# A change to a kernel

A Trainium2 kernel in raw Bass. Each change is traced through the code before it is run; then its result is given, and at the end why.

## The inputs

From the reference program:

~~~python
kernel_name = 'mk_gnn_resnorm_d4_gnn_r16_31a1ea'
~~~

The reference program's inputs, by name, type and shape:

~~~text
x: float32 [3125, 64]
src: int32 [103125]
dst: int32 [103125]
edge_attr_16: float32 [103125, 16]
edge_type_16: int32 [103125]
edge_type_4: int32 [103125]
edge_weight1: float32 [103125, 1]
L0_gnn_We: float32 [16, 64]
L0_gnn_be: float32 [64]
L0_gnn_W1: float32 [64, 64]
L0_gnn_b1: float32 [64]
L0_gnn_W2: float32 [64, 64]
L0_gnn_b2: float32 [64]
L1_gnn_We1: float32 [64, 128]
L1_gnn_as_e1: float32 [8, 16]
L1_gnn_ad_e1: float32 [8, 16]
L1_gnn_b_e1: float32 [128]
L1_gnn_bn1_g: float32 [128]
L1_gnn_bn1_b: float32 [128]
L1_gnn_We2: float32 [128, 256]
L1_gnn_as_e2: float32 [8, 32]
L1_gnn_ad_e2: float32 [8, 32]
L1_gnn_b_e2: float32 [32]
L1_gnn_Wd1: float32 [32, 128]
L1_gnn_as_d1: float32 [8, 16]
L1_gnn_ad_d1: float32 [8, 16]
L1_gnn_b_d1: float32 [128]
L1_gnn_bn2_g: float32 [128]
L1_gnn_bn2_b: float32 [128]
L1_gnn_Wd2: float32 [128, 512]
L1_gnn_as_d2: float32 [8, 64]
L1_gnn_ad_d2: float32 [8, 64]
L1_gnn_b_d2: float32 [64]
L2_gnn_W: float32 [4, 64, 64]
L2_gnn_b: float32 [4, 64]
L2_gnn_w_ih: float32 [192, 64]
L2_gnn_w_hh: float32 [192, 64]
L2_gnn_b_ih: float32 [192]
L2_gnn_b_hh: float32 [192]
L3_gnn_weight: float32 [16, 64, 64]
~~~

## The kernel

This version passes the check below. Parts that the changes do not touch are left out, as marked.

~~~python
from contextlib import ExitStack
import concourse.bass as bass
from concourse import mybir
ALU = mybir.AluOpType
ACT = mybir.ActivationFunctionType
AX = mybir.AxisListType.X
F32 = mybir.dt.float32
I32 = mybir.dt.int32
BF16 = mybir.dt.bfloat16
N, E, D = 3125, 103125, 64
NB = 25
NP = NB * 128
# ... lines 13 to 41 left out
def build(nc, I, out):
    with ExitStack() as ctx:
# ... lines 44 to 53 left out
        ps = [ctx.enter_context(nc.psum_tensor(f"ps{i}", [128, 512], F32)) for i in range(8)]
# ... lines 55 to 585 left out
        def sync_weights(kin, C, W_in, as_in, ad_in):
            HC = 8 * C
# ... lines 588 to 675 left out
        tile_mm, tile_oh, tile_out = sig("gat_tile_mm"), sig("gat_tile_oh"), sig("gat_tile_out")
# ... lines 677 to 723 left out
                v.tensor_tensor_scan(out=nrow, data0=onec[0:1, 0:1].to_broadcast([1, SPL]), data1=frs, initial=-1.0,
                                     op0=ALU.mult, op1=ALU.add).then_inc(*V.one())
            elif gi == 5:
                v.tensor_tensor(out=frs[:, 0:SPL - 1], in0=frs[:, 0:SPL - 1], in1=grs[:, 1:SPL],
                                op=ALU.add).then_inc(*V.one())
            elif gi == 7:
                v.wait_ge(*V.now())
                v.tensor_copy(winS[:, 0:NS], nrow[:, 0:SW].rearrange("o (b c) -> o b c", c=128)[:, :, 0]).then_inc(*V.one())
                v.tensor_scalar(grs, frs, -BIG, None, ALU.mult).then_inc(*V.one())
                mark["slot_first"] = V.now()
            elif gi == 24:
                v.wait_ge(rel_in.sem, 32)
                v.tensor_tensor(out=relS[:, 0:NS], in0=relS[:, 0:NS], in1=first_s, op=ALU.subtract).then_inc(*V.one())
        KT = 2 * KG
        odd_row = [ACC[:, 2 * SPL + 128 * KT * j:2 * SPL + 128 * KT * (j + 1)] for j in range(2)]
        o_k = 2 * SPL + 256 * KT
        odd_key, odd_low = ACC[:, o_k:o_k + NT], ACC[:, o_k + 2 * NT:o_k + 3 * NT].bitcast(I32)
        odd_type, odd_mul = ACC[:, o_k + NT:o_k + 2 * NT].bitcast(I32), ACC[:, o_k + 3 * NT:o_k + 3 * NT + NT // 2]
        odd_unit = ps[7][:, 256:512]
        odd_type_in, odd_in = dsig("odd_types_in"), [dsig("odd_keys0_in"), dsig("odd_keys1_in")]
        def sync_odd_keys(j):
            if j == 0:
                s.dma_start(odd_type, I["et4T"][:, :]).then_inc(*odd_type_in.one())
            if j >= 2:
                s.wait_ge(*mark["odd", j - 2])
            n = min(KT, NT - KT * j)
            row = key_d.rearrange("p j -> (p j)")[128 * KT * j:128 * (KT * j + n)]
            s.dma_start(odd_row[j % 2][:, 0:128 * n], row.partition_broadcast(128)).then_inc(*odd_in[j % 2].one())
        def vector_odd_keys():
            v.memset(odd_unit, 1.0).then_inc(*V.one())
            v.tensor_scalar(odd_low, dstT[:, :], 511, None, ALU.bitwise_and).then_inc(*V.one())
            v.wait_ge(odd_type_in.sem, 16)
            v.scalar_tensor_tensor(out=odd_key, in0=srcT[:, :], scalar=4.0, in1=odd_type, op0=ALU.mult,
                                   op1=ALU.add).then_inc(*V.one())
            v.wait_ge(*V.now())
            v.scalar_tensor_tensor(out=odd_key, in0=odd_low, scalar=12800.0, in1=odd_key, op0=ALU.mult,
                                   op1=ALU.add).then_inc(*V.one())
            v.wait_ge(*V.now())
        def vector_odd_counts(gi):
            j, (c0, n) = gi // 2, GR[gi]
            if gi % 2 == 0:
                v.wait_ge(odd_in[j % 2].sem, 16 * (j // 2 + 1))
            for c in range(c0 + 1, c0 + n, 2):
                row = odd_row[j % 2][:, 128 * (c - 1 - KT * j):128 * (c + 1 - KT * j)]
                count = v.scalar_tensor_tensor(out=row, in0=row, scalar=odd_key[:, c:c + 1], in1=odd_unit, op0=ALU.is_equal,
                                               op1=ALU.mult, accum_out=odd_mul[:, c // 2:c // 2 + 1])
            count.then_inc(*V.one())
            mark["odd", j] = V.now()
            if gi == NGR - 1:
                v.wait_ge(*V.now())
                v.tensor_copy(cval[:, 1::2], odd_mul).then_inc(*odd_ready.one())
        def vector_pair_slots(gi):
            b = gi - 10
            if gi == 8:
                v.wait_ge(*V.now())
                v.scalar_tensor_tensor(out=passed[:, 0:128], in0=ident[:, :], scalar=1.0, in1=iota[:, :], op0=ALU.mult,
                                       op1=ALU.mult, accum_out=pidx).then_inc(*V.one())
            elif gi == 9:
                v.wait_ge(pair_in.sem, 16)
                v.wait_ge(pair_nos.sem, 1)
                v.tensor_tensor(out=pair_s, in0=pair_dst[:, ::2], in1=pair_no, op=ALU.add).then_inc(*V.one())
            elif 0 <= b < NS2:
                for less, least, sums in ((0, pidx, upto), (1, onec[:, 0:1], upto0)):
                    v.wait_ge(*V.now())
                    v.scalar_tensor_tensor(out=passed[:, 1:], in0=pair_s[:, 1:], scalar=float(less - 128 * b), in1=least.to_broadcast(
                        [128, NT // 2 - 1]), op0=ALU.add, op1=ALU.is_le, accum_out=sums[:, b:b + 1]).then_inc(*V.one())
            elif b == NS2:
                v.wait_ge(*V.now())
                v.scalar_tensor_tensor(out=win2, in0=iota[0:1, 0:NS2], scalar=128.0, in1=upto0[0:1, :], op0=ALU.mult,
                                       op1=ALU.subtract).then_inc(*V.one())
                v.tensor_tensor(out=rel2, in0=upto0, in1=upto, op=ALU.subtract).then_inc(*V.one())
                v.wait_ge(*V.now())
                v.tensor_scalar(rel2, rel2, pidx, None, ALU.add).then_inc(*V.one())
        PLANES = {16: (72, 2, 64), 32: (100, 3, 64), 64: (106, 5, 96)}
        BK = (0, 1, 2, 3, 5, 6, 7)
        STORES = ((0, 8), (8, 8), (16, 8), (24, 1))
        def gat(name, kin, C, dst, following, bn):
            HC = 8 * C
            RW = HC + 8
            M, NPL, MX = PLANES[C]
# ... lines 804 to 810 stand in the diff
            av, dv = wl[:, 512:512 + HC], wl[:, 1024:1024 + HC]
            ht = dram(name + "_h", (NP, RW))
            dtb = dram(name + "_d", (NP, 8))
            hb = arena[:, 0:NB * RW].rearrange("p (b f) -> p b f", f=RW)
            pr = arena[0:kin, NB * RW:NB * RW + HC]
            wa = arena[0:kin, NB * RW + HC:NB * RW + HC + 16]
            CB = 512 // HC
            chunks = [(b0, min(CB, NB - b0)) for b0 in range(0, NB, CB)]
            sco = ps[4][:, 0:16 * NB].rearrange("p (b k) -> p b k", k=16)
            ini = small[:, 96:152].rearrange("p (j h) -> p j h", h=8)
            iniT = small[:, 152:208]
            ini_d = dram(name + "_ini", (896, 8))
            sdt_d = edge_d.rearrange("(e q) h -> e (q h)", e=128)
            layer = "abcd".index(name)
            p0, p1 = EARLY + GAP * layer, NT - GAP - LATE
            tm0, to0, tq0 = tile_mm.sent, tile_oh.sent, tile_out.sent
            pk0, et0, mx0, lg0, pb0, wr0 = (x.sent for x in (packed, eT, mxT, logit, prob, wready))
            sc_0, sd_0, tn0, to_0, hot0, smm0, sad0 = (
                x.sent for x in (scale_mm, scaled, turned, turn_out, slot_hot, slot_mm, slot_add))
            g0 = [x.sent for x in gat_g]
            l0 = [x.sent for x in lists_g]
            d0_, sc0, b0_ = (x.sent for x in (gat_d, gat_sc, gat_b))
            weights = gat_w.now()
            ii0, io0, ib0, tab0 = ini_in.sent, ini_out.sent, ini_back.sent, tab.sent
            def sync_table():
                if layer == 0:
                    sync_slot_map()
                s.wait_ge(*mark["scores"])
                s.dma_start(dtb.rearrange("(b p) h -> p b h", p=128), sdn[:, :, :]).then_inc(*gat_d.one())
                s.wait_ge(*mark["row_s"])
                for b0, n in STORES:
                    for i, (c0, m) in enumerate(chunks):
                        if c0 < b0 + n and c0 + m > b0:
                            s.wait_ge(*mark["row_h", i])
                    s.dma_start(ht[128 * b0:128 * (b0 + n), :].rearrange("(b p) f -> p b f", p=128),
                                hb[:, b0:b0 + n, :]).then_inc(*tab.one())
                s.wait_ge(ini_in.sem, ii0 + 16 * 7)
                s.dma_start(ini_d.rearrange("(j p) h -> p j h", p=128), ini).then_inc(*ini_out.one())
                s.wait_ge(*ini_out.now())
                s.dma_start(fw[0:56, :], ini_d.rearrange("(g k) h -> g (k h)", k=KG)).then_inc(*ini_back.one())
            def vector_table():
                v.wait_ge(*weights)
                v.wait_ge(*V.now())
                for k, vec in ((0, av), (1, dv)):
                    v.wait_ge(*V.now())
                    v.tensor_tensor(out=pr, in0=w, in1=vec[0:kin, :], op=ALU.mult).then_inc(*V.one())
                    v.wait_ge(*V.now())
                    v.tensor_reduce(out=wa[:, 8 * k:8 * k + 8], in_=pr.rearrange("p (h c) -> p h c", h=8),
                                    axis=AX, op=ALU.add).then_inc(*V.one())
                mark["wa"] = V.now()
                v.wait_ge(*t2v.next())
                v.tensor_copy(sdn[:, :, :], sco[:, :, 8:16]).then_inc(*V.one())
                mark["scores"] = V.now()
                v.tensor_copy(hb[:, :, 0:8], sco[:, :, 0:8]).then_inc(*V.one())
                mark["row_s"] = V.now()
                for i, (b0, n) in enumerate(chunks):
                    if i % 2:
                        v.wait_ge(*t2v.next())
                        v.tensor_copy(hb[:, b0:b0 + n, 8:RW],
                                      ps[BK[i % 7]][:, 0:n * HC].rearrange("p (b f) -> p b f", f=HC)).then_inc(*V.one())
                        mark["row_h", i] = V.now()
                v.memset(ACC[:, 0:NPL * SPL], 0.0).then_inc(*V.one())
                mark["sums_zero"] = V.now()
                v.wait_ge(tab.sem, tab0 + 16 * len(STORES))
                if RS > RW + 8:
                    v.memset(gbr[:, :, RW:RS], 0.0).then_inc(*V.one())
                v.wait_ge(*t2v.next())
                v.tensor_copy(iniT, ps[4][:, 448:504]).then_inc(*V.one())
                v.tensor_copy(count, iota[:, :]).then_inc(*V.one())
                v.wait_ge(*V.now())
            def scalar_table():
                for i, (b0, n) in enumerate(chunks):
                    if i % 2 == 0:
                        a.wait_ge(*t2a.next())
                        a.activation(hb[:, b0:b0 + n, 8:RW],
                                     ps[BK[i % 7]][:, 0:n * HC].rearrange("p (b f) -> p b f", f=HC),
                                     ACT.Copy).then_inc(*A.one())
                        mark["row_h", i] = A.now()
            def tensor_table():
                t.wait_ge(*weights)
# ... lines 891 to 922 left out
            RT = 32 if C == 64 else 48
            OHT = 24 if C == 64 else 32
# ... lines 925 to 936 left out
            def set_of(tile):
                return tile // S + 1
# ... lines 939 to 952 left out
                    v.wait_ge(tile_mm.sem, tm0 + set_of(c - OHT + 7))
                v.tensor_tensor(out=ohr[:, k:k + n, :], in0=count.unsqueeze(1).to_broadcast([128, n, 128]),
                                in1=rel[:, c:c + n].unsqueeze(2).to_broadcast([128, n, 128]),
                                op=ALU.is_equal).then_inc(*tile_oh.one())
            def vector_edge_scores(gi):
                b, (c, n) = gi % 2, GR[gi]
                k = c % RT
                v.wait_ge(gat_g[gi % 3].sem, g0[gi % 3] + 16 * sum(GR[x][1] for x in range(gi % 3, gi + 1, 3)))
                v.tensor_copy(sc[:, b, 0:8 * n].rearrange("p (k h) -> p k h", h=8),
                              gbr[:, k:k + n, 0:8]).then_inc(*packed.one())
            def vector_edge_logits(gi):
                b, (c, n) = gi % 2, GR[gi]
                r = 8 * n
                e, sg = et[0:r, b, :], seg[0:r, gi % 4, :]
                v.wait_ge(*lists_of(gi))
                v.wait_ge(eT.sem, et0 + gi + 1)
                v.tensor_tensor_scan(out=e, data0=sg[:, 0:128], data1=dR[0:r, :], initial=iniT[0:r, gi:gi + 1],
                                     op0=ALU.add, op1=ALU.max).then_inc(*V.one())
                v.wait_ge(*V.now())
                v.tensor_tensor(out=e, in0=e, in1=eR[0:r, :], op=ALU.add).then_inc(*V.one())
                v.wait_ge(*V.now())
                v.scalar_tensor_tensor(out=e, in0=e, scalar=0.2, in1=e, op0=ALU.mult, op1=ALU.max).then_inc(*V.one())
                v.wait_ge(*V.now())
                v.tensor_tensor_scan(out=fw[0:r, :], data0=sg[:, 0:128], data1=e, initial=-BIG, op0=ALU.add,
                                     op1=ALU.max).then_inc(*V.one())
                v.wait_ge(*V.now())
                v.tensor_tensor_scan(out=rv(ml[0:r, :]), data0=rv(sg[:, 1:129]), data1=rv(fw[0:r, :]), initial=-BIG,
                                     op0=ALU.add, op1=ALU.max).then_inc(*V.one())
                v.wait_ge(*V.now())
                v.tensor_tensor(out=e, in0=e, in1=ml[0:r, :], op=ALU.subtract).then_inc(*logit.one())
            def vector_edge_weights(gi):
                b, (c, n) = gi % 2, GR[gi]
                rows = gbr[:, c % RT:c % RT + n, :]
                v.wait_ge(mxT.sem, mx0 + gi + 1)
                wk = wp[:, 0:8 * n].rearrange("p (k h) -> p k h", h=8)
                v.tensor_tensor(out=wk, in0=pC[:, 0:8 * n].rearrange("p (k h) -> p k h", h=8),
                                in1=wsT[:, c:c + n].unsqueeze(2).to_broadcast([128, n, 8]), op=ALU.mult).then_inc(*V.one())
                v.tensor_tensor(out=rows[:, :, mxc:mxc + 8],
                                in0=mC[:, 0:8 * n].rearrange("p (k h) -> p k h", h=8),
                                in1=endT[:, c:c + n].unsqueeze(2).to_broadcast([128, n, 8]), op=ALU.mult)
                v.wait_ge(*V.now())
                v.tensor_copy(rows[:, :, 0:8], wk)
                for c1, m in halves(gi):
                    j = c1 - c
                    for q in range(j, j + m, PIECE):
                        n_ = min(PIECE, j + m - q)
                        gv = rows[:, q:q + n_, 8:RW].rearrange("p k (h c) -> p k h c", h=8)
                        product = v.tensor_tensor(out=gv, in0=gv,
                                                  in1=wk[:, q:q + n_, :].unsqueeze(3).to_broadcast([128, n_, 8, C]),
                                                  op=ALU.mult)
                    product.then_inc(*wready.one())
            def vector_edge_prepare(gi):
                hs = halves(gi)
                vector_edge_scores(gi)
                if layer < 3:
                    vector_edge_onehot(*hs[0])
                vector_edge_logits(gi)
                for half in hs[0 if layer == 3 else 1:]:
                    vector_edge_onehot(*half)
            def vector_pass():
                vector_edge_prepare(0)
                if layer == 2:
                    vector_odd_keys()
                for gi in range(NGR):
                    vector_edge_weights(gi)
                    if gi + 1 < NGR:
                        vector_edge_prepare(gi + 1)
                    if layer == 0:
                        vector_slot_map(gi)
                        vector_pair_slots(gi)
                    if layer == 2:
                        vector_odd_counts(gi)
            def scalar_exp(gi):
                b, (c, n) = gi % 2, GR[gi]
                e = et[0:8 * n, b, :]
                a.wait_ge(logit.sem, lg0 + gi + 1)
                a.activation(e, e, ACT.Exp).then_inc(*prob.one())
            def planes(tile):
                st, k = tile // S, tile % S
                if C == 16:
# ... lines 1033 to 1039 stand in the diff
                    a.wait_ge(tile_mm.sem, tm0 + set_of(tile))
                    if tile:
                        a.wait_ge(tile_out.sem, tq0 + set_of(tile) - 1)
                else:
                    a.wait_ge(*A.now())
                win = A5[0:M, :, tile:SPL]
                pl = planes(tile)
                if C == 64:
                    a.activation(win[:, 0:4, bass.ds(reg, 128)], pl[0].rearrange("p (i c) -> p i c", c=128),
                                 ACT.Copy)
                    a.activation(win[:, 4, bass.ds(reg, 128)], pl[1], ACT.Copy).then_inc(*(tile_out if last else A).one())
                else:
                    a.activation(win[:, 0:NPL, bass.ds(reg, 128)], pl[0].rearrange("p (i c) -> p i c", c=128),
                                 ACT.Copy).then_inc(*(tile_out if last else A).one())
            def scalar_pass():
                a.wait_ge(*mark["sums_zero"])
                scalar_exp(0)
                for gi in range(NGR):
                    c, n = GR[gi]
                    _, regs = nc.values_load_multi_w_load_instructions(
                        dstT[0:1, c:c + n], engines=[mybir.EngineType.Activation], min_val=0, max_val=N,
                        skip_runtime_bounds_check_because="dstT is clamped to 0..N when it is loaded")
                    for k in range(n):
                        scalar_slots(c + k, regs[k])
                        if k == min(EXP, n - 1) and gi + 1 < NGR:
                            scalar_exp(gi + 1)
            def tensor_turn_scores(gi):
                b, (c, n) = gi % 2, GR[gi]
                t.wait_ge(*lists_of(gi))
                t.wait_ge(packed.sem, pk0 + gi + 1)
                t.transpose(dR[0:8 * n, :], sdl[:, gi % 4, 0:8 * n], ident[:, :])
                t.transpose(eR[0:8 * n, :], sc[:, b, 0:8 * n], ident[:, :]).then_inc(*eT.one())
            def tensor_turn_back(gi):
                b, (c, n) = gi % 2, GR[gi]
                r = 8 * n
                t.wait_ge(logit.sem, lg0 + gi + 1)
                t.transpose(mC[:, 0:r], ml[0:r, :], ident[0:r, 0:r])
                t.wait_ge(prob.sem, pb0 + gi + 1)
                t.transpose(pC[:, 0:r], et[0:r, b, :], ident[0:r, 0:r]).then_inc(*mxT.one())
            def tensor_tile(tile):
                if tile % 8 == 0:
                    t.wait_ge(wready.sem, wr0 + half_no[tile] + 1)
                    t.wait_ge(tile_oh.sem, to0 + half_no[tile] + 1)
                if tile % S == 0 and tile >= R * S:
                    t.wait_ge(tile_out.sem, tq0 + set_of(tile) - R)
                pl, oh = planes(tile), ohr[:, tile % OHT, :]
                for i in range(NPL):
                    o = pl[i // 4][:, 128 * (i % 4):128 * (i % 4) + 128]
                    mm = t.matmul(o, gbr[:, tile % RT, M * i:M * i + M], oh, start=True, stop=True)
                if tile % S == S - 1 or tile == NT - 1:
                    mm.then_inc(*tile_mm.one())
            def tensor_pass():
                tensor_turn_scores(0)
                tensor_turn_back(0)
                for gi in range(NGR):
                    c, n = GR[gi]
                    if TURN < 0 and gi + 1 < NGR:
                        tensor_turn_scores(gi + 1)
                    for k in range(n):
                        tensor_tile(c + k)
                        if k == TURN and gi + 1 < NGR:
                            tensor_turn_scores(gi + 1)
                        if k == BACK and gi + 1 < NGR:
                            tensor_turn_back(gi + 1)
            def gpsimd_pass():
                g.wait_ge(*tab.now())
                if layer == 0:
                    g.iota(pair_no, [[1, NT // 2]], base=0, channel_multiplier=0).then_inc(*pair_nos.one())
                for gi in range(NGR):
                    c0, n = GR[gi]
                    for c in range(c0, c0 + n):
                        if c >= RT and c % S == 0:
                            g.wait_ge(tile_mm.sem, tm0 + set_of(c - RT))
                        g.indirect_dma_start(
                            out=gbr[:, c % RT, 0:RW], out_offset=None, in_=ht,
                            in_offset=bass.IndirectOffsetOnAxis(ap=srcT[:, c:c + 1], axis=0)).then_inc(*gat_g[gi % 3].one())
                        if layer == 3:
                            scatter_counts(p0 + (p1 - p0) * c // NT, p0 + (p1 - p0) * (c + 1) // NT)
                s0 = p0 if layer < 3 else p1
                scatter_counts(s0, s0 + TAIL_)
# ... lines 1120 to 1167 left out
            def sync_slots():
# ... lines 1169 to 1172 left out
                if dst is not None:
                    s.dma_start(small[0:C, 0:1], dst[1].unsqueeze(1)).then_inc(*gat_b.one())
# ... lines 1175 to 1259 left out
            def vector_merge():
                v.wait_ge(*V.now())
                for j in range(len(CHS) + 1):
                    if j < len(CHS):
                        c, w_ = CHS[j]
                        for i in range(NPL):
                            v.wait_ge(scale_mm.sem, sc_0 + j * NPL + i + 1)
                            x = A5[0:M, NPL - 1 - i, c:c + w_]
                            v.tensor_tensor(out=x, in0=x, in1=ps[(j * NPL + i) % 3][0:M, 0:w_],
# ... lines 1269 to 1302 left out
            def tensor_scales(j, i0, i1):
                if j < len(CHS):
                    c, w_ = CHS[j]
                    for i in range(i0, min(i1, NPL)):
# ... lines 1307 to 1309 left out
                        t.matmul(ps[n % 3][0:M, 0:w_], hx[C][n % 3][:, M * p:M * p + M], share[n % 3][:, c:c + w_],
                                 start=True, stop=True).then_inc(*scale_mm.one())
            def tensor_merge_slots():
                t.wait_ge(share_out.sem, sh0 + 48)
                for j in range(len(CHS) + 1):
                    tensor_scales(j, 0, 3 if j else NPL)
                    for b in blocks(j - 1):
# ... lines 1317 to 1319 left out
                        for i in range(NPL):
                            mm = t.matmul(ps[3 + b % 2][:, 0:nout], A5[0:M, i, 128 * b:128 * b + 128],
                                          sel[C][0:M, nout * i:nout * i + nout], start=(i == 0), stop=(i == NPL - 1))
# ... lines 1323 to 1328 left out
            def vector_mean():
                if dst is not None:
                    v.wait_ge(gat_b.sem, b0_ + 16)
                    v.wait_ge(*slot_add.now())
                    v.tensor_scalar(dst[0][0:C, 0:NP], nsum[0:C, 0:NP], 0.125, small[0:C, 0:1], ALU.mult,
# ... lines 1334 to 1403 left out
        both, wzr, wnn = acc4[:, 0, :], wl[:, 256:384], wl[:, 384:512]
# ... lines 1405 to 1923 left out
~~~

## The check

Each version is built for the chip and then run in the instruction-level simulator with its race detector on. The run must end, and the outputs must be finite and agree with the reference within bounds. A version can fail by a data race, a semaphore race, a deadlock, NaN or inf, wrong values, a read of memory that it has not written, or a refusal by the build. The simulator fills memory that was never written with NaN and refuses most reads of bytes that still belong to an earlier tile.

## Change 1, to the kernel above

~~~diff
--- before.py
+++ after.py
@@ -804,7 +804,7 @@
             RS = M * NPL
             mxc = M * (NPL - 1) + MX
             nout = 128 if dst is None else C
-            S, R = {16: (4, 3), 32: (2, 3), 64: (2, 2)}[C]
+            S, R = {16: (4, 3), 32: (2, 3), 64: (1, 3)}[C]
             PIECE = 128 // C
             TURN, BACK, EXP = (7, 10, 8) if C == 64 else (-1, 11, 7)
             w = wl[0:kin, 0:HC]
@@ -1033,7 +1033,7 @@
                     return [ps[2 * (st % R) + k // 2][0:M, 256 * (k % 2):256 * (k % 2) + 256]]
                 if C == 32:
                     return [ps[2 * (st % R) + k][0:M, 0:384]]
-                return [ps[2 * (st % R) + k][0:M, 0:512], ps[4 + st % R][0:M, 128 * k:128 * k + 128]]
+                return [ps[2 * (st % R)][0:M, 0:512], ps[2 * (st % R) + 1][0:M, 0:128]]
             def scalar_slots(tile, reg):
                 last = tile % S == S - 1 or tile == NT - 1
                 if tile % S == 0:
~~~

### Trace

1. The diff by hunk. Hunk one sets `S, R` for C=64 from (2, 2) to (1, 3), which alters `set_of`, the `tile % S` tests, and the counts on `tile_mm` and `tile_out`. Hunk two alters `planes` for C=64: the four-plane view moves to `ps[2 * (st % R)]` and the fifth plane to `ps[2 * (st % R) + 1][0:M, 0:128]`. C=16 and C=32 are untouched.

2. Do the shapes fit? For C=64, M=106 and NPL=5. `tensor_tile` takes `pl[i // 4]`, so i=0..3 give columns 0..511 of `pl[0]` and i=4 gives columns 0..127 of `pl[1]`. Each output is 128 fp32 columns inside one 2 KiB bank. ScalarE reads `pl[0]` as 4 x 128 and `pl[1]` as 128. Both views match their readers.

3. Which banks? Tile 0 gets banks 0 and 1, tile 1 gets 2 and 3, tile 2 gets 4 and 5, tile 3 gets 0 and 1. Before, pairs used 0..3 plus 4 and 5. The union is 0..5 both times. The aliases `dR`, `eR`, `mC`, `pC` are left out, but no bank joins the pass's set. `odd_unit` sits in `ps[7]`, outside it.

4. Can PE overwrite a bank that ScalarE still reads? Tile 3 meets `tile >= R * S` (3 >= 3) and waits `tile_out` for tq0 + 4 - 3 = tq0+1, tile 0's copy. Tile 100 waits tq0+98, so tiles 0..97 are out, and tile 97 has 100's banks (both are 1 mod 3). The increment sits on the second activation only; the first reads the four-plane bank. The Trainium skill's tensor page calls ACT's queue strict FIFO, so the second's completion covers the first.

5. Can ScalarE read too early? `last` is now always true, and so is `tile % S == 0`. Tile 0 waits tm0+1; tile t waits tm0+t+1. `mm.then_inc(*tile_mm.one())` fires once per tile, on the fifth matmul. Matmuls complete in program order, so all five planes have landed.

6. What replaces `a.wait_ge(*A.now())`? Odd tiles used it to order overlapping windows of `A5`. Now each tile after the first waits `tile_out` for tq0 + set_of(tile) - 1 = tq0+t, which is exactly the previous tile's second copy. Successive writes at overlapping `reg` offsets stay ordered. The increment comes only from ScalarE and the thresholds only grow, so no other increment can satisfy one.

7. Gather ring, RT=32: c=32 waits tm0+1 (tile 0), c=33 now waits tm0+2 (tile 1), c=47 waits tm0+16. Formerly one wait covered a pair; now each slot has its own. One-hot ring, OHT=24: filling c=24..31 waits set_of(7)=8, so tiles 0..7 are consumed. Both rings remain guarded.

8. Does a shallower tile pipeline, three instead of four, close a cycle? With KG=16 (896 rows over 56) and E=103125, a 16-tile group takes `TURN, BACK, EXP = (7, 10, 8)`. PE at k=7 needs ScalarE through k=4, then turns scores. ScalarE runs slots through k=8, which need only `tile_mm` for k=8, then blocks in `scalar_exp(gi+1)`. PE at k=9 needs outputs through k=6, and at k=10 through k=7, both before that block. PE then waits for `logit` and `prob`. VectorE needs the turned scores, already issued, and for the first one-hot half only tiles of the previous group; gathers for the next group also need only that group. So logits complete, exp runs, and PE goes on. The second one-hot half needs tiles through k=7, reached earlier. No cycle.

9. First use after the table: `sco` and the `iniT` source lie in `ps[4]`, now first written by tile 2. PE waits `wready` and `tile_oh` before tile 0, and VectorE raises both after `iniT` is copied. The `BK` copies precede `tab`, which precedes the gathers and those weights. Both are ordered.

10. At the end, the merge reuses `ps[0..2]` after `share_out`. The last three tiles may sit in banks 0..5. The producer of `share` and the wait on `tile_out` are in omitted lines; `tile_out` still ends on the last tile, through counted increments.

11. Weighing: no fault was found in the printed lines. The riskiest new access is the fifth plane in bank `2 * (st % R) + 1`, closed by `t.wait_ge(tile_out.sem, tq0 + set_of(tile) - R)`. The remaining doubt is a hidden line relying on S=2. The forecast is a pass.

Verdict before the run: it passes the check (chance of passing: 90 in 100).

### Result

The version passed the check. It also gave the right result on a Trainium2 chip.

## Why change 1 passed

A near version failed with a data race:

~~~text
PsumBankConflict: PSUM bank conflict (core 0): Activation READ(ps4) and the earlier PE WRITE(ps4) both use PSUM bank 4, partitions 0-31, and nothing orders them: the earlier instruction is PE instruction #8030 and engine Activation is only synchronized with PE instructions through #8020.
Prior Instruction I-80695 :  PE Matmult out=[dt.float32@ps4_set+256:[[512, 106], [1, 128]]] in=[dt.float32@pool_set+17216:[[23516, 128], [1, 128]], dt.float32@pool_set+1484:[[23516, 128], [1, 106]]] start_tensor_calc=True stop_tensor_calc=True tile_size=(128, 128) tile_position=(0, 0)  update:S[gat_tile_mm]++1
[cut]
~~~

From that version to this one:

~~~diff
--- before.py
+++ after.py
@@ -805,5 +805,5 @@
             mxc = M * (NPL - 1) + MX
             nout = 128 if dst is None else C
-            S, R = {16: (4, 3), 32: (2, 3), 64: (1, 5)}[C]
+            S, R = {16: (4, 3), 32: (2, 3), 64: (1, 3)}[C]
             PIECE = 128 // C
             TURN, BACK, EXP = (7, 10, 8) if C == 64 else (-1, 11, 7)
@@ -1034,7 +1034,5 @@
                 if C == 32:
                     return [ps[2 * (st % R) + k][0:M, 0:384]]
-                r = st % R
-                fifth = ps[4][0:M, 128 * r:128 * r + 128] if r < 4 else ps[7][0:M, 256:384]
-                return [ps[r if r < 4 else 5][0:M, 0:512], fifth]
+                return [ps[2 * (st % R)][0:M, 0:512], ps[2 * (st % R) + 1][0:M, 0:128]]
             def scalar_slots(tile, reg):
                 last = tile % S == S - 1 or tile == NT - 1
~~~

Up to three C=64 tiles are in flight, so the pass could most easily break where PE fills one tile's planes while ScalarE copies another's. Now `[ps[2 * (st % R)][0:M, 0:512], ps[2 * (st % R) + 1][0:M, 0:128]]` gives each of the three its own two banks among 0 to 5. A pair is reused only after `t.wait_ge(tile_out.sem, tq0 + set_of(tile) - R)`: tile 3 waits for tile 0's second copy.

The near version kept the same wait with R=5 but placed four of its five tiles' fifth planes in one bank, `ps[4][0:M, 128 * r:128 * r + 128]`. The write at `ps4_set+256` is r=2. ScalarE was synchronized through PE #8020 and the write is #8030. Ten instructions are two tiles of five matmuls, so the reader was likely copying the r=0 fifth plane while PE wrote two tiles ahead. The columns are disjoint, but the PSUM page says two engines may not use one bank and quadrant at once, whatever the columns, and the message applies that rule.

The trace in hindsight. The forecast was right. Steps 3 and 4 decided it together: separate bank pairs for tiles 0, 1 and 2, then reuse only after the copy from three tiles back. The recount agrees: tile 100 waits tq0+98, and tiles 97 and 100 are both 1 mod 3. Step 11 credits the wait alone, yet the near version has that wait too; the bank map of step 3 is the other half. Step 3's remark on `dR`, `eR`, `mC` and `pC`, step 7's one-hot condition and step 10's end of pass touched left-out lines. The result settles those doubts and the one about a hidden line relying on S=2, for the simulator's check and the one reported chip run.

To carry over. When a change to PSUM ring depth or tile placement lets PE run ahead of ScalarE, list every bank of each tile in flight and check that no two unordered tiles share one, even at disjoint columns. Then check that the reuse wait counts back exactly one ring.
